# A change to a kernel

A Trainium2 kernel in raw Bass. Each change is traced through the code before it is run; then its result is given, and at the end why.

## The inputs

From the reference program:

~~~python
kernel_name = 'mk_decoder_postln_d1_seqx_r4_8e2ea2'
~~~

The reference program's inputs, by name, type and shape:

~~~text
x: float32 [32, 256, 256]
ctx_1024: float32 [32, 77, 256]
L0_attn_w_qkv: float32 [256, 768]
L0_attn_b_qkv: float32 [768]
L0_attn_w_proj: float32 [256, 256]
L0_attn_b_proj: float32 [256]
L0_xattn_w_q: float32 [256, 1024]
L0_xattn_w_k: float32 [256, 1024]
L0_xattn_w_v: float32 [256, 1024]
L0_xattn_w_o: float32 [1024, 256]
L0_ffn_k0: bool [512, 1024]
L0_ffn_k1: bool [1024, 1024]
L0_ffn_k2: bool [1024, 256]
L0_ffn_s0: float32 []
L0_ffn_s1: float32 []
L0_ffn_s2: float32 []
~~~

## The kernel

This version passes the check below. Parts that the changes do not touch are left out, as marked.

~~~python
from contextlib import ExitStack
import concourse.bass as bass
from concourse import mybir
F32 = mybir.dt.float32
F32R = mybir.dt.float32r
F16 = mybir.dt.float16
BF16 = mybir.dt.bfloat16
U8 = mybir.dt.uint8
ALU = mybir.AluOpType
ACT = mybir.ActivationFunctionType
AX_X = mybir.AxisListType.X
P = 128
MASKED = -1e30
LOWEST = -3e38
EPS = 1e-5
def nth(i, per, k):
    return i * per + k
def decoder_layer(nc, x, ctx, w_qkv, b_qkv, w_proj, b_proj, w_q, w_k, w_v, w_o, k0, k1, k2, s0, s1, s2, out):
    B, S, D = x.shape
    SK = ctx.shape[1]
    H = 16
    HD = D // H
    XD = w_q.shape[1] // H
    F = k1.shape[0]
    KD = D // P
    TB = S // P
    NP = H // 2
    KX = w_q.shape[1] // P
    KF = F // P
    R1_SCALE = 1.0 / 16
    CT = 112
# ... lines 32 to 38 stand in the diff
    ROW_M = 3 * HD
    with ExitStack() as stack:
        def sb(name, shape, dt):
            return stack.enter_context(nc.sbuf_tensor(name, shape, dt))
        def sem(name):
            return stack.enter_context(nc.semaphore(name))
# ... lines 45 to 49 left out
        wq_l = sb("wq_l", [P, KD, H * XD], F32R)
        wo_h = sb("wo_h", [P, KX, D], F32R)
        wo_l = sb("wo_l", [P, KX, D], F32R)
        w0 = sb("w0", [P, KD, F], F16)
# ... lines 54 to 70 stand in the diff
        stats = sb("stats", [P, 3, TB, 6], F32)
        mv = sb("mv", [P, 3, TB, 2], F32)
        var_eps = sb("var_eps", [P, 3, TB], F32)
        rstd = sb("rstd", [P, 3, TB], F32)
        q_st = sb("q_st", [P, NP, S], F32R)
# ... lines 76 to 78 left out
        with ExitStack() as first:
            def sb1(name, shape, dt):
                return first.enter_context(nc.sbuf_tensor(name, shape, dt))
# ... lines 82 to 91 left out
        x_in = sb("x_in", [P, TB, D], F32)
        xb = sb("xb", [P, TB, D], F32)
        xt_h = sb("xt_h", [P, KD, S], F32R)
# ... lines 95 to 103 stand in the diff
        o_l = sb("o_l", [P, KD, S], F32R)
        x1 = sb("x1", [P, TB, D], F32)
        v2 = sb("v2", [SK, H * XD], F32)
        q2 = sb("q2", [P, KX, S], F32)
        o_raw = q2[:, 0:4, :]
        o_c = q2[:, 4:6, :]
# ... lines 110 to 112 left out
        x2 = sb("x2", [P, TB, D], F32)
        x2t_h = sb("x2t_h", [P, KD, S], F16)
        x2t_l = sb("x2t_l", [P, KD, S], F16)
        r0_h = sb("r0_h", [P, KF, S], F16)
        r0_l = sb("r0_l", [P, KF, S], F16)
        r1_h = sb("r1_h", [P, KF, S], F16)
        r1_l = sb("r1_l", [P, KF, S], F16)
        y3 = sb("y3", [P, TB, D], F32)
        junk = sb("junk", [P, 2, 3 * P], BF16)
        ps = stack.enter_context(nc.psum_tensor("ps", [P, 8, 512], F32))
        w_in = [sem(f"w_in{n}") for n in range(5)]
        kb_in = [sem(f"kb_in{n}") for n in range(2)]
        small_in = sem("small_in")
        c_loaded = [sem(f"c_loaded{n}") for n in range(2)]
        k_saved = [sem(f"k_saved{n}") for n in range(4)]
        v_saved = [sem(f"v_saved{n}") for n in range(4)]
        zero_saved = sem("zero_saved")
        x_loaded = sem("x_loaded")
# ... lines 131 to 137 stand in the diff
        w_high = sem("w_high")
        w_low = sem("w_low")
        w_bin = sem("w_bin")
        coef = sem("coef")
        pe_ct, pe_k2, pe_v2 = (sem("pe_" + n) for n in "ct k2 v2".split())
        a_ct, a_k2, d_ct, d_v2 = (sem(n) for n in "a_ct a_k2 d_ct d_v2".split())
        pe_xt, pe_qk, pe_v, pe_x2t = (sem("pe_" + n) for n in "xt qk v x2t".split())
        pe_sq, pe_mt, pe_st, pe_pv, pe_pj, pe_x1t = (sem("pe_" + n) for n in "sq mt st pv pj x1t".split())
        pe_q2, pe_s2, pe_p2t, pe_o2, pe_wo = (sem("pe_" + n) for n in "q2 s2 p2t o2 wo".split())
        pe_z0, pe_z1, pe_z2 = (sem("pe_" + n) for n in "z0 z1 z2".split())
        a_xt, a_qk, a_x2t, a_nm, a_p, a_o, a_oh = (sem("a_" + n) for n in "xt qk x2t nm p o oh".split())
        a_x1t, a_q2, a_e2, a_p2t, a_o2h, a_r0, a_r1, a_y3 = (
            sem("a_" + n) for n in "x1t q2 e2 p2t o2h r0 r1 y3".split())
        d_xt, d_qk, d_v, d_x2t, d_mx, d_rc, d_on, d_ol, d_y1, d_x1, d_x1t = (
            sem("d_" + n) for n in "xt qk v x2t mx rc on ol y1 x1 x1t".split())
        d_m2, d_b2, d_s2, d_i2, d_o2l, d_y2, d_x2, d_r0, d_r1, d_y3, d_out = (
# ... lines 154 to 156 left out
        g_xb, g_p, g_p2 = sem("g_xb"), sem("g_p"), sem("g_p2")
# ... lines 158 to 163 left out
        qk_d = nc.dram_tensor("qk_scratch", [2, P, 2 * KD, S], F32, kind="Internal").ap()
# ... lines 165 to 176 left out
        def qkv_pieces(dst):
            pieces = [(stage_qkv[:, :, 2 * D:], dst[:, :, 2 * D:])]
            for kk in range(KD):
                for m in range(2 * KD):
                    src = stage_qkv[:, kk, (m // 2) * D:(m // 2 + 1) * D].rearrange("p (n e d) -> p e d n", e=2, d=HD)
# ... lines 182 to 195 left out
        def _(sp):
            def load_ctx(g):
# ... lines 198 to 200 left out
                rows = ctx_rows[TILE0[g] * CT:(TILE0[g] + n) * CT, :]
# ... lines 202 to 219 left out
            load_ctx(1)
# ... lines 221 to 228 stand in the diff
            sp.wait_ge(const_pool, N_CONST)
            sp.dma_start(zero_d, q_st[0:2, :, :].bitcast(F32)).then_inc(zero_saved, 16)
# ... lines 231 to 255 left out
            def load_keys_values(i):
                rows = bass.ds(i * SK, SK)
# ... lines 258 to 266 left out
            def head_stacks(j):
# ... lines 268 to 271 left out
                sp.dma_start(q_st[ROW_M:64 + ROW_M + 1:64, :, :].bitcast(F32), zero_d).then_inc(q_stacked, 16)
                sp.wait_ge(qk_saved, nth(j, 32, 32))
                for e in range(2):
                    src = qk_d[:, :, e, :].rearrange("a (d p) t -> (a d) p t", p=NP)
                    r = 64 * e
                    sp.dma_start(q_st[r + HD:r + 3 * HD, :, :].bitcast(F32), src).then_inc(q_stacked, 16)
                    sp.dma_start(q_st[r:r + HD, :, :].bitcast(F32), src[0:HD]).then_inc(q_stacked, 16)
                for e in range(2):
                    src = qk_d[:, :, KD + e, :].rearrange("a (d p) t -> (a d) p t", p=NP)
# ... lines 281 to 293 stand in the diff
                if more:
                    load(i + 1)
                for m in range(KD):
                    sp.wait_ge(a_o, nth(i, 2, m + 1))
                    for part, dst in ((1, s_c), (0, o_c)):
                        for e in range(2):
                            sp.dma_start(dst[64 * e:64 * e + 64, m, :], o_raw[part::2, 2 * m + e, :])\
                              .then_inc(o_packed[m], 16)
                if more:
                    head_stacks(i + 1)
# ... lines 304 to 316 stand in the diff
                attention(i, i - 2)
            attention(B - 1, B - 3, more=False)
# ... lines 319 to 322 left out
        def _(pool):
            pool.memset(ident[:], 0.0).then_inc(const_pool, 1)
            pool.wait_ge(const_pool, 1)
            pool.affine_select(out=ident[:], in_=ident[:], compare_op=ALU.not_equal, fill=1.0, base=0,
                               pattern=[[-1, P]], channel_multiplier=1).then_inc(const_pool, 1)
            pool.memset(q_st[:].bitcast(F32), 0.0).then_inc(const_pool, 1)
            pool.memset(k_bd[:].bitcast(F32), 0.0).then_inc(const_pool, 1)
            pool.memset(k2_bd[:], 0.0).then_inc(const_pool, 1)
            pool.memset(causal[:], 0.0).then_inc(const_pool, 1)
# ... lines 332 to 346 stand in the diff
            def attention(i, f, g, more=True):
# ... lines 348 to 367 stand in the diff
                pool.tensor_scalar(var_eps[:, n, :], mv[:, n, :, 1], EPS, None, ALU.add).then_inc(g_ve[n], 1)
                pool.wait_ge(g_ve[n], nth(i, 1, 1))
                pool.tensor_tensor(rstd[:, n, :], var_eps[:, n, :], minus_half[:], ALU.pow).then_inc(g_rs[n], 1)
            biased(0)
            attention(0, None, None)
            attention(1, 0, None)
# ... lines 374 to 380 stand in the diff
        def _(act):
            def split_high(job):
                act.wait_ge(w_in[job], 32 if job == 2 else 16)
                for src, dst in split_pieces(job, 0):
# ... lines 385 to 393 left out
            def keys_out(g, j):
# ... lines 395 to 399 left out
                act.activation(k_out[k % 4][:, 0:n], ps[:, 2 + k % 2, 0:n], ACT.Copy).then_inc(a_k2, 1)
            def relu(bank, r_h, pe_z, done, f, u):
                act.wait_ge(pe_z, nth(f, 4, u + 1))
                act.activation(r_h[:, 2 * u:2 * u + 2, :], ps[:, bank, :], ACT.Relu).then_inc(done, 1)
            def transposed_x(j):
                act.wait_ge(pe_xt, nth(j, 1, 1))
                act.activation(xt_h[:], ps[:, 4, :], ACT.Copy).then_inc(a_xt, 1)
            def queries_keys(j, u):
                act.wait_ge(pe_qk, nth(j, 2, u + 1))
# ... lines 409 to 417 stand in the diff
                    act.wait_ge(stored, nth(f, 16, 0))
                act.activation(y3[:], x2[:], ACT.Copy).then_inc(a_y3, 1)
            def cross_queries(i, u):
                act.wait_ge(pe_q2, nth(i, 4, u + 1))
                act.activation(q2[:, 2 * u:2 * u + 2, :], ps[:, 6 + u % 2, :], ACT.Copy).then_inc(a_q2, 1)
            def cross_exp(i, t):
                act.wait_ge(d_b2, nth(i, KX, t + 1))
                act.activation(p2[:, t], p2[:, t], ACT.Exp).then_inc(a_e2, 1)
            def cross_probs(i, t):
# ... lines 427 to 429 left out
                act.activation(p2_t[:, t % 4, :], ps[0:SK, 2 + t % 2, :], ACT.Copy).then_inc(a_p2t, 1)
# ... lines 431 to 466 stand in the diff
                act.activation(xt_h[:], ps[:, 3, :], ACT.Copy).then_inc(a_x1t, 1)
                if not first:
                    relu(1, r1_h, pe_z1, a_r1, f, 1)
# ... lines 470 to 483 left out
                cross_exp(i, 7)
# ... lines 485 to 492 stand in the diff
                cross_probs(i, 7)
                cross_output(i, 2)
# ... lines 495 to 503 stand in the diff
            split_high(0)
            split_high(1)
            ctx_high(0)
            for g in range(NG):
# ... lines 508 to 510 left out
                        ctx_high(g + 1)
# ... lines 512 to 521 stand in the diff
                attention(i, False, i - 1)
            attention(B - 1, False, B - 2, more=False)
# ... lines 524 to 530 left out
        def _(dve):
# ... lines 532 to 562 left out
            def layer_norm_apply(n, dst, y, done, i):
                dve.wait_ge(g_rs[n], nth(i, 1, 1))
                for b in range(TB):
                    dve.tensor_scalar(dst[:, b, :], y[:, b, :], mv[:, n, b, 0:1], rstd[:, n, b:b + 1],
                                      ALU.subtract, ALU.mult).then_inc(done, 1)
            def relu_low(bank, r_h, r_l, high_done, done, f, u):
                dve.wait_ge(high_done, nth(f, 4, u + 1))
                dve.scalar_tensor_tensor(r_l[:, 2 * u:2 * u + 2, :], ps[:, bank, :].rearrange("p (a t) -> p a t", a=2),
# ... lines 571 to 577 stand in the diff
                        k = 2 * h + b
                        width = (b + 1) * P
                        if not (isinstance(i, int) and i == 0 and k < 4):
                            dve.wait_ge(d_mx, nth(i, 2 * H, k - 3))
# ... lines 582 to 588 stand in the diff
                dve.wait_ge(a_xt, nth(j, 1, 1))
                dve.tensor_tensor(xt_l[:].rearrange("p a b -> p (a b)"), ps[:, 4, :],
                                  xt_h[:].rearrange("p a b -> p (a b)").bitcast(F32), ALU.subtract).then_inc(d_xt, 1)
            def queries_keys(j, m):
                dve.wait_ge(a_qk, nth(j, 4, 2 * (m // 2) + 2))
                dve.scalar_tensor_tensor(qk_l[:, m, :], ps[:, 6 + m // 2, (m % 2) * S:(m % 2 + 1) * S],
                                         bias_qk[:, m:m + 1], qk_h[:, m, :].bitcast(F32),
# ... lines 596 to 604 stand in the diff
                dve.wait_ge(d_rc, nth(i, 2, m + 1))
                dve.tensor_tensor(o_c[:, m, :], o_c[:, m, :], s_c[:, m, :], ALU.mult).then_inc(d_on, 1)
            def self_output_low(i, m):
                dve.wait_ge(a_oh, nth(i, 2, m + 1))
                dve.tensor_tensor(o_l[:, m, :], o_c[:, m, :], o_h[:, m, :].bitcast(F32), ALU.subtract).then_inc(d_ol, 1)
# ... lines 610 to 617 left out
            def cross_sum(i, t):
                dve.wait_ge(a_e2, nth(i, KX, t + 1))
                dve.tensor_reduce(sum2[:, t, :], p2[:, t], AX_X, ALU.add).then_inc(d_s2, 1)
# ... lines 621 to 623 left out
            def cross_output_low(i, u):
                dve.wait_ge(a_o2h, nth(i, 4, u + 1))
                dve.tensor_tensor(o2_l[:, 2 * u:2 * u + 2, :].rearrange("p a b -> p (a b)"), ps[:, 6 + u % 2, :],
# ... lines 627 to 634 stand in the diff
                    transposed_x2(f)
# ... lines 636 to 654 stand in the diff
                        queries_keys(i + 1, m)
                    self_values(i + 1)
                dve.wait_ge(pe_pj, nth(i, 1, 1))
                dve.tensor_tensor(x1[:].rearrange("p a b -> p (a b)"), ps[:, 4, :],
                                  xb[:].rearrange("p a b -> p (a b)"), ALU.add).then_inc(d_y1, 1)
# ... lines 660 to 667 left out
                if not first:
# ... lines 669 to 674 stand in the diff
                cross_below(i, 1)
# ... lines 676 to 681 left out
                cross_inverse(i, KX - 2)
# ... lines 683 to 707 stand in the diff
                                  x2t_h[:].rearrange("p a b -> p (a b)"), ALU.subtract).then_inc(d_x2t, 1)
            def ffn_sum(f, b):
                dve.wait_ge(a_y3, nth(f, 1, 1))
                dve.wait_ge(pe_z2, nth(f, 2, b + 1))
                dve.scalar_tensor_tensor(y3[:, b, :], ps[:, b, 0:D], ffn_coef[:, 3:4], y3[:, b, :],
                                         ALU.mult, ALU.add).then_inc(d_y3, 1)
# ... lines 714 to 720 stand in the diff
                dve.wait_ge(coef, 2)
# ... lines 722 to 761 left out
            for n in range(NP):
                self_max(0, n)
            attention(0, True, None, None)
            attention(1, False, 0, None)
# ... lines 766 to 772 stand in the diff
            layer_norm_stats(2, y3, B - 2)
            ffn_norm(B - 2)
            for u in range(4):
                relu_low(u % 2, r0_h, r0_l, a_r0, d_r0, B - 1, u)
# ... lines 777 to 783 left out
        def _(pe):
# ... lines 785 to 805 left out
            def all_values(g, j):
                m = 2 * TILE0[g] + j
                rows = slice((j // 2) * CT, (j // 2 + 1) * CT)
# ... lines 809 to 830 left out
            def tokens_by_weights(dst, a_h, a_l, b, w_h, w_l, cols):
                rows = slice(b * P, (b + 1) * P)
# ... lines 833 to 837 left out
            def layer0(f, m):
                u = m // 2
                if m == 0:
                    pe.wait_ge(a_x2t, nth(f, 1, 1))
                    pe.wait_ge(d_x2t, nth(f, 1, 1))
                if m >= 4 and m % 2 == 0:
                    pe.wait_ge(d_r0, nth(f, 4, u - 1))
                for half, x2t in enumerate((x2t_h, x2t_l)):
                    for kk in range(KD):
                        last = pe.matmul(ps[:, u % 2, (m % 2) * S:(m % 2 + 1) * S], w0[:, kk, m * P:(m + 1) * P],
                                         x2t[:, kk, :], start=half == 0 and kk == 0, stop=half == 1 and kk == KD - 1)
                if m % 2:
                    last.then_inc(pe_z0, 1)
            def layer1(f, q):
                m, part = q // 4, q % 4
# ... lines 853 to 859 left out
                for kk in (2 * part, 2 * part + 1):
                    dst = ps[:, u % 2, (m % 2) * S:(m % 2 + 1) * S]
# ... lines 862 to 865 left out
            def layer2(f, b, blocks=range(KF)):
                if b == 0 and blocks[0] == 0:
                    pe.wait_ge(d_r1, nth(f, 4, 4))
                rows = slice(b * P, (b + 1) * P)
                for kk in blocks:
                    pe.matmul(ps[:, b, 0:D], r1_h[:, kk, rows], w2[:, kk, :], start=kk == 0, stop=False)
                    last = pe.matmul(ps[:, b, 0:D], r1_l[:, kk, rows], w2[:, kk, :], start=False, stop=kk == KF - 1)
                if kk == KF - 1:
                    last.then_inc(pe_z2, 1)
# ... lines 875 to 888 stand in the diff
                    for kb in (1, 0):
# ... lines 890 to 906 stand in the diff
                transposes(x_in, 4, j, pe_xt)
            def queries_keys(j, u):
                for m in (2 * u, 2 * u + 1):
                    last = weights_by_tokens(ps[:, 6 + m // 2, (m % 2) * S:(m % 2 + 1) * S], wqkv_h, wqkv_l,
                                             slice(m * P, (m + 1) * P), xt_h, xt_l)
                    if m % 2:
                        last.then_inc(pe_qk, 1)
            def self_values(j):
                for b in range(TB):
# ... lines 916 to 925 stand in the diff
                    pe.wait_ge(a_q2, nth(i, 4, u - 1))
                for t in (2 * u, 2 * u + 1):
                    last = weights_by_tokens(ps[:, 6 + u % 2, (t % 2) * S:(t % 2 + 1) * S], wq_h, wq_l,
# ... lines 929 to 949 left out
            def cross_values(i, t):
# ... lines 951 to 957 left out
                for e in range(2):
                    last = pe.matmul(ps[64 * e:64 * e + 64, 6 + u % 2, (t % 2) * S:(t % 2 + 1) * S],
                                     v2[:, (2 * t + e) * XD:(2 * t + e + 1) * XD], p2_t[:, t % 4, e * S:(e + 1) * S],
# ... lines 961 to 966 stand in the diff
                for n, (a, w) in enumerate(((o2_h, wo_h), (o2_h, wo_l), (o2_l, wo_h))):
                    for b in range(TB):
                        last = pe.matmul(ps[:, 4 + b, 0:D], a[:, t, b * P:(b + 1) * P], w[:, t, :],
                                         start=t == 0 and n == 0, stop=t == KX - 1 and n == 2)
                if t == KX - 1:
                    last.then_inc(pe_wo, 1)
            def layer1_until(f, q0, q1):
# ... lines 974 to 1014 stand in the diff
                layer1_until(f, 0, Z_PJ)
                pe.wait_ge(a_oh, nth(i, 2, 2))
# ... lines 1017 to 1025 left out
                pe.wait_ge(ctx_loaded, nth(i, 48, 48))
                if more:
# ... lines 1028 to 1084 stand in the diff
                pe.wait_ge(d_ct, g + 1)
# ... lines 1086 to 1098 left out
            queries_keys(0, 1)
            self_values(0)
            pe.wait_ge(q_stacked, 80)
# ... lines 1102 to 1108 stand in the diff
            attention(1, 0, None)
# ... lines 1110 to 1114 left out
            pe.wait_ge(d_y3, nth(B - 2, 2, 1))
# ... lines 1116 to 1141 left out
~~~

## The check

Each version is built for the chip and then run in the instruction-level simulator with its race detector on. The run must end, and the outputs must be finite and agree with the reference within bounds. A version can fail by a data race, a semaphore race, a deadlock, NaN or inf, wrong values, a read of memory that it has not written, or a refusal by the build. The simulator fills memory that was never written with NaN and refuses most reads of bytes that still belong to an earlier tile.

## Change 1, to the kernel above

~~~diff
--- before.py
+++ after.py
@@ -32,7 +32,7 @@
     GROUPS = (4, 4, 4, 4, 3, 3)
     TILE0 = tuple(sum(GROUPS[:n]) for n in range(len(GROUPS)))
     NG = len(GROUPS)
-    N_CONST = 12
+    N_CONST = 11
     assert sum(GROUPS) * CT == B * SK
     SELF_SCALE = float(HD) ** -0.5
     CROSS_SCALE = float(XD) ** -0.5
@@ -54,17 +54,17 @@
         w1 = sb("w1", [P, KF, F], F16)
         w2 = sb("w2", [P, KF, D], F16)
         bias_qk = sb("bias_qk", [P, 2 * KD], F32)
-        bias_v = sb("bias_v", [P, TB, D], F32)
+        bias_v = sb("bias_v", [P, D], F32)
         bias_p = sb("bias_p", [P, TB, D], F32)
         ident = sb("ident", [P, P], F32)
-        causal = sb("causal", [P, 3 * P], BF16)
+        causal = sb("causal", [P, 2 * P], BF16)
         minus_half = sb("minus_half", [P, TB], F32)
         scal = sb("scal", [P, 3], F32)
         sgn = sb("sgn", [P, 2], F32)
         tmp2 = sb("tmp2", [P, 2], F32)
         ffn_coef = sb("ffn_coef", [P, 4], F32)
         row_max = sb("row_max", [P, TB, H], F32)
-        neg_max = sb("neg_max", [H, S], F32R)
+        neg_max = sb("neg_max", [H // 2, 2, S], F32R)
         max2 = sb("max2", [P, KX, 4], F32)
         sum2 = sb("sum2", [P, KX, 4], F32)
         inv2 = sb("inv2", [P, KX, 4], F32)
@@ -95,9 +95,9 @@
         xt_l = sb("xt_l", [P, KD, S], F32R)
         o2_h = sb("o2_h", [P, KX, S], F32R)
         o2_l = sb("o2_l", [P, KX, S], F32R)
-        probs = sb("probs", [P, 4, 512], F32)
+        probs = sb("probs", [P, 6, 512], F32)
         probs_flat = probs[:].rearrange("p a b -> p (a b)")
-        pr = probs_flat[:, 0:2 * 768].rearrange("p (n a b) -> p n a b", n=2, a=2)
+        pr = probs_flat[:, 0:4 * 768].rearrange("p (n a b) -> p n a b", n=4, a=2)
         qk_h = probs_flat[:, 0:4 * S].bitcast(F32R).rearrange("p (m t) -> p m t", m=4)
         qk_l = probs_flat[:, 4 * S:8 * S].bitcast(F32R).rearrange("p (m t) -> p m t", m=4)
         o_h = sb("o_h", [P, KD, S], F32R)
@@ -131,7 +131,7 @@
         ctx_loaded = sem("ctx_loaded")
         q_stacked = sem("q_stacked")
         k_stacked = sem("k_stacked")
-        max_stacked = sem("max_stacked")
+        max_stacked = [sem(f"max_stacked{n}") for n in range(2)]
         o_packed = [sem(f"o_packed{m}") for m in range(KD)]
         stored = sem("stored")
         const_pool = sem("const_pool")
@@ -221,8 +221,8 @@
             for m in range(2 * KD):
                 src = b_qkv[(m // 2) * D:(m // 2 + 1) * D].rearrange("(p e d) -> e d p", e=2, d=HD)[m % 2]
                 sp.dma_start(bias_qk[:, m:m + 1], src, allow_slow_non_contiguous=True).then_inc(small_in, 16)
+            sp.dma_start(bias_v[:], b_qkv[2 * D:3 * D].partition_broadcast(P)).then_inc(small_in, 16)
             for b in range(TB):
-                sp.dma_start(bias_v[:, b, :], b_qkv[2 * D:3 * D].partition_broadcast(P)).then_inc(small_in, 16)
                 sp.dma_start(bias_p[:, b, :], b_proj.partition_broadcast(P)).then_inc(small_in, 16)
             for n, s in enumerate((s0, s1, s2)):
                 sp.dma_start(scal[:, n:n + 1], s.partition_broadcast(P)).then_inc(small_in, 16)
@@ -281,13 +281,14 @@
                     r = 64 * e
                     sp.dma_start(k_bd[r:r + 2 * HD, :, e, :].bitcast(F32), src).then_inc(k_stacked, 16)
                     sp.dma_start(k_bd[r + 2 * HD:r + 3 * HD, :, e, :].bitcast(F32), src[0:HD]).then_inc(k_stacked, 16)
-            def stack_max(j):
-                sp.wait_ge(a_nm, nth(j, 1, 1))
+            def stack_max(j, half):
+                sp.wait_ge(a_nm, nth(j, 2, half + 1))
                 sp.wait_ge(q_stacked, nth(j, 80, 80))
                 for e in range(2):
-                    sp.dma_start(q_st[64 * e + ROW_M:64 * e + ROW_M + 1, :, :].bitcast(F32),
-                                 neg_max[e::2, :].bitcast(F32)).then_inc(max_stacked, 16)
+                    sp.dma_start(q_st[64 * e + ROW_M:64 * e + ROW_M + 1, 4 * half:4 * half + 4, :].bitcast(F32),
+                                 neg_max[e::2, half, :].bitcast(F32)).then_inc(max_stacked[half], 16)
             def attention(i, g, first=False, more=True):
+                stack_max(i, 1)
                 if not first:
                     sp.wait_ge(pe_o2, nth(i, KX, 0))
                 load_keys_values(i)
@@ -304,13 +305,13 @@
                 if g is not None:
                     store(g)
                 if more:
-                    stack_max(i + 1)
+                    stack_max(i + 1, 0)
             def store(f):
                 sp.wait_ge(d_out, nth(f, 2, 2))
                 sp.dma_start(out_rows[bass.ds(f * S, S), :].rearrange("(b p) d -> p b d", p=P), y3[:])\
                   .then_inc(stored, 16)
             head_stacks(0)
-            stack_max(0)
+            stack_max(0, 0)
             attention(0, None, first=True)
             attention(1, None)
             with sp.Fori(2, B - 1) as i:
@@ -332,15 +333,13 @@
             pool.memset(minus_half[:], -0.5).then_inc(const_pool, 1)
             pool.memset(v[:], 1.0).then_inc(const_pool, 1)
             pool.wait_ge(const_pool, 8)
-            for c in (0, 2):
-                tri = causal[:, c * P:(c + 1) * P]
-                pool.affine_select(out=tri, in_=tri, compare_op=ALU.is_ge, fill=MASKED, base=0,
-                                   pattern=[[-1, P]], channel_multiplier=1).then_inc(const_pool, 1)
-            pool.wait_ge(const_pool, 10)
+            pool.affine_select(out=causal[:, P:], in_=causal[:, P:], compare_op=ALU.is_ge, fill=MASKED, base=0,
+                               pattern=[[-1, P]], channel_multiplier=1).then_inc(const_pool, 1)
+            pool.wait_ge(const_pool, 9)
             for e in range(2):
                 pool.memset(k_bd[64 * e + 32:64 * e + 64, :, e, :].bitcast(F32), 1.0).then_inc(const_pool, 1)
-                pool.wait_ge(const_pool, 11 + e)
-            pool.wait_ge(small_in, 16 * 11)
+                pool.wait_ge(const_pool, 10 + e)
+            pool.wait_ge(small_in, 16 * 10)
             def biased(j):
                 pool.wait_ge(x_loaded, nth(j, 16, 16))
                 pool.tensor_tensor(xb[:], x_in[:], bias_p[:], ALU.add).then_inc(g_xb, 1)
@@ -348,20 +347,19 @@
                 for n in range(NP):
                     pool.wait_ge(a_p, nth(i, NP, n + 1))
                     pool.sem_inc(passed_pool, 1)
-                    diag = pr[:, n % 2, :, 0:2 * P].rearrange("p a (b q) -> p a b q", b=2)
+                    diag = pr[:, n % 4, :, 0:2 * P].rearrange("p a (b q) -> p a b q", b=2)
                     pool.affine_select(out=diag, in_=diag, compare_op=ALU.is_ge, fill=0.0, base=0,
                                        pattern=[[0, 2], [0, 2], [1, P]], channel_multiplier=-1).then_inc(g_p, 1)
-                    if n == 0 and f is not None:
-                        inverse_deviation(1, f)
-                    if n == NP - 1 and g is not None:
-                        inverse_deviation(2, g)
+                if more:
+                    biased(i + 1)
+                if g is not None:
+                    inverse_deviation(2, g)
                 inverse_deviation(0, i)
-                if more:
-                    biased(i + 1)
                 for t in range(KX):
                     pool.wait_ge(d_i2, nth(i, KX, t + 1))
                     pool.tensor_tensor(p2[:, t], p2[:, t], inv2[:, t, :].unsqueeze(2).to_broadcast([P, 4, SK]),
                                        ALU.mult).then_inc(g_p2, 1)
+                inverse_deviation(1, i)
             def inverse_deviation(n, i):
                 pool.wait_ge(d_ag[n], nth(i, 2, 2))
                 pool.sem_inc(passed_pool, 1)
@@ -374,7 +372,6 @@
             with pool.Fori(2, B - 1) as i:
                 attention(i, i - 1, i - 2)
             attention(B - 1, B - 2, B - 3, more=False)
-            inverse_deviation(1, B - 1)
             inverse_deviation(2, B - 2)
             inverse_deviation(2, B - 1)
         @block.scalar
@@ -409,9 +406,10 @@
                 for m in (2 * u, 2 * u + 1):
                     act.activation(qk_h[:, m, :], ps[:, 6 + u, (m % 2) * S:(m % 2 + 1) * S], ACT.Identity,
                                    bias=bias_qk[:, m:m + 1]).then_inc(a_qk, 1)
-            def negated_max(j):
-                act.wait_ge(pe_mt, nth(j, 1, 1))
-                act.activation(neg_max[:], ps[0:H, 2, 0:S], ACT.Copy, scale=-1.0).then_inc(a_nm, 1)
+            def negated_max(j, half):
+                act.wait_ge(pe_mt, nth(j, 2, half + 1))
+                src = (ps[0:H // 2, 5, S:2 * S], ps[0:H // 2, 2, 0:S])[half]
+                act.activation(neg_max[:, half, :], src, ACT.Copy, scale=-1.0).then_inc(a_nm, 1)
             def residual(f, first_f):
                 act.wait_ge(d_x2, nth(f, 2, 2))
                 if not first_f:
@@ -431,36 +429,46 @@
             def cross_output(i, u):
                 act.wait_ge(pe_o2, nth(i, KX, 2 * u + 2))
                 act.activation(o2_h[:, 2 * u:2 * u + 2, :], ps[:, 6 + u % 2, :], ACT.Copy).then_inc(a_o2h, 1)
+            def self_probs(i, n):
+                act.wait_ge(pe_st, nth(i, NP, n + 1))
+                if n >= 4:
+                    act.wait_ge(pe_pv, nth(i, 4, n // 2 - 1))
+                b = 4 + 2 * (n % 2)
+                act.activation(pr[:, n % 4, :, :], ps[:, b:b + 2, P:512], ACT.Exp, scale=SELF_SCALE).then_inc(a_p, 1)
+            def self_output(i, m):
+                act.wait_ge(pe_pv, nth(i, 4, 2 * m + 2))
+                act.activation(o_raw[:, 2 * m:2 * m + 2, :], ps[:, 2 + m, :], ACT.Copy).then_inc(a_o, 1)
+            def self_output_high(i, m):
+                act.wait_ge(d_on, nth(i, 2, m + 1))
+                act.activation(o_h[:, m, :], o_c[:, m, :], ACT.Copy).then_inc(a_oh, 1)
             def attention(i, first, f, first_f=False, more=True):
-                for n in range(NP):
-                    act.wait_ge(pe_st, nth(i, NP, n + 1))
-                    if n >= 2:
-                        act.wait_ge(pe_pv, nth(i, NP, n - 1))
-                    b = 4 + 2 * (n % 2)
-                    act.activation(pr[:, n % 2, :, :], ps[:, b:b + 2, P:512], ACT.Exp, scale=SELF_SCALE)\
-                       .then_inc(a_p, 1)
-                    if n == 3 and not first:
-                        transposed_x2(f)
-                    if n == 6 and not first:
-                        relu(0, r0_h, pe_z0, a_r0, f, 0)
-                    if n == NP - 1 and more:
-                        transposed_x(i + 1)
-                    if n in (5, NP - 1):
-                        m = n // (NP - 1)
-                        act.wait_ge(pe_pv, nth(i, NP, 4 * m + 4))
-                        act.activation(o_raw[:, 2 * m:2 * m + 2, :], ps[:, 2 + m, :], ACT.Copy).then_inc(a_o, 1)
+                self_probs(i, 0)
+                negated_max(i, 1)
+                for n in range(1, 5):
+                    self_probs(i, n)
+                if not first:
+                    transposed_x2(f)
+                self_probs(i, 5)
+                self_output(i, 0)
+                self_probs(i, 6)
+                if not first:
+                    relu(0, r0_h, pe_z0, a_r0, f, 0)
+                self_probs(i, 7)
+                if more:
+                    transposed_x(i + 1)
+                self_output(i, 1)
                 if not first:
                     relu(1, r0_h, pe_z0, a_r0, f, 1)
+                self_output_high(i, 0)
+                if not first:
                     relu(0, r0_h, pe_z0, a_r0, f, 2)
-                act.wait_ge(d_on, nth(i, 2, 1))
-                act.activation(o_h[:, 0, :], o_c[:, 0, :], ACT.Copy).then_inc(a_oh, 1)
+                if more:
+                    queries_keys(i + 1, 0)
                 if not first:
                     relu(1, r0_h, pe_z0, a_r0, f, 3)
                 if more:
-                    queries_keys(i + 1, 0)
                     queries_keys(i + 1, 1)
-                act.wait_ge(d_on, nth(i, 2, 2))
-                act.activation(o_h[:, 1, :], o_c[:, 1, :], ACT.Copy).then_inc(a_oh, 1)
+                self_output_high(i, 1)
                 if not first:
                     relu(0, r1_h, pe_z1, a_r1, f, 0)
                 act.wait_ge(pe_x1t, nth(i, 1, 1))
@@ -485,8 +493,6 @@
                 cross_probs(i, 3)
                 cross_output(i, 0)
                 cross_probs(i, 4)
-                if not first:
-                    relu(0, r1_h, pe_z1, a_r1, f, 2)
                 cross_probs(i, 5)
                 cross_output(i, 1)
                 cross_probs(i, 6)
@@ -495,9 +501,11 @@
                 cross_output(i, 3)
                 if not first:
                     residual(f, first_f)
+                    relu(0, r1_h, pe_z1, a_r1, f, 2)
+                if more:
+                    negated_max(i + 1, 0)
+                if not first:
                     relu(1, r1_h, pe_z1, a_r1, f, 3)
-                if more:
-                    negated_max(i + 1)
             def transposed_x2(f):
                 act.wait_ge(pe_x2t, nth(f, 1, 1))
                 act.activation(x2t_h[:], ps[:, 0, :], ACT.Copy).then_inc(a_x2t, 1)
@@ -512,10 +520,10 @@
                 if g < 3:
                     split_high(g + 2)
             transposed_x(0)
-            act.wait_ge(small_in, 16 * 11)
+            act.wait_ge(small_in, 16 * 10)
             queries_keys(0, 0)
             queries_keys(0, 1)
-            negated_max(0)
+            negated_max(0, 0)
             attention(0, True, None)
             attention(1, False, 0, first_f=True)
             with act.Fori(2, B - 1) as i:
@@ -571,7 +579,7 @@
                                          0.0, r_h[:, 2 * u:2 * u + 2, :], ALU.max, ALU.subtract).then_inc(done, 1)
             def self_max(i, n):
                 dve.wait_ge(pe_sq, nth(i, NP, n + 1))
-                bank = 2 + 4 * (n % 2)
+                bank = 0 if n < 2 else 2 + 4 * (n % 2)
                 for e in range(2):
                     h = 2 * n + e
                     for b in range(TB):
@@ -582,7 +590,7 @@
                         dve.sem_inc(passed_dve, 1)
                         dve.tensor_tensor_reduce(out=junk[:, e, b * P:b * P + width],
                                                  in0=ps[:, bank + b, e * width:(e + 1) * width],
-                                                 in1=causal[:, b * P:b * P + width], scale=1.0, scalar=LOWEST,
+                                                 in1=causal[:, (1 - b) * P:], scale=1.0, scalar=LOWEST,
                                                  op0=ALU.add, op1=ALU.max, accum_out=row_max[:, b, h:h + 1])\
                            .then_inc(d_mx, 1)
             def transposed_x(j):
@@ -596,9 +604,9 @@
                                          ALU.add, ALU.subtract).then_inc(d_qk, 1)
             def self_values(j):
                 dve.wait_ge(pe_v, nth(j, 1, 1))
-                dve.tensor_tensor(v[:, :, :, 0::2].rearrange("p b h d -> p (b h) d"),
-                                  ps[:, 5, :].rearrange("p (m d) -> p m d", d=HD),
-                                  bias_v[:].rearrange("p b (h d) -> p (b h) d", d=HD), ALU.add).then_inc(d_v, 1)
+                dve.tensor_tensor(v[:, :, :, 0::2], ps[:, 5, :].rearrange("p (b h d) -> p b h d", b=TB, d=HD),
+                                  bias_v[:].rearrange("p (h d) -> p h d", d=HD).unsqueeze(1).to_broadcast([P, TB, H, HD]),
+                                  ALU.add).then_inc(d_v, 1)
             def self_output(i, m):
                 dve.wait_ge(o_packed[m], nth(i, 64, 64))
                 dve.reciprocal(s_c[:, m, :], s_c[:, m, :]).then_inc(d_rc, 1)
@@ -627,8 +635,6 @@
                                   o2_h[:, 2 * u:2 * u + 2, :].rearrange("p a b -> p (a b)").bitcast(F32),
                                   ALU.subtract).then_inc(d_o2l, 1)
             def attention(i, first, f, g, more=True):
-                if not first:
-                    layer_norm_apply(1, x2, x2, d_x2, f)
                 if g is not None:
                     ffn_sum(g, 0)
                 if not first:
@@ -636,19 +642,19 @@
                 if g is not None:
                     ffn_sum(g, 1)
                     layer_norm_stats(2, y3, g)
+                self_output(i, 0)
                 if not first:
                     relu_low(0, r0_h, r0_l, a_r0, d_r0, f, 0)
                 if more:
                     transposed_x(i + 1)
                 if not first:
                     relu_low(1, r0_h, r0_l, a_r0, d_r0, f, 1)
-                self_output(i, 0)
+                self_output_low(i, 0)
                 if not first:
                     relu_low(0, r0_h, r0_l, a_r0, d_r0, f, 2)
-                self_output_low(i, 0)
+                self_output(i, 1)
                 if not first:
                     relu_low(1, r0_h, r0_l, a_r0, d_r0, f, 3)
-                self_output(i, 1)
                 self_output_low(i, 1)
                 if more:
                     for m in range(4):
@@ -669,6 +675,8 @@
                     relu_low(1, r1_h, r1_l, a_r1, d_r1, f, 1)
                 if g is not None:
                     ffn_norm(g)
+                if more:
+                    self_max(i + 1, 0)
                 cross_max(i, 0)
                 cross_below(i, 0)
                 cross_max(i, 1)
@@ -683,25 +691,33 @@
                 cross_sum(i, KX - 1)
                 cross_output_low(i, 0)
                 cross_inverse(i, KX - 1)
-                if not first:
-                    relu_low(0, r1_h, r1_l, a_r1, d_r1, f, 2)
+                if more:
+                    self_max(i + 1, 1)
                 cross_output_low(i, 1)
                 cross_output_low(i, 2)
                 cross_output_low(i, 3)
                 if more:
-                    for n in range(6):
-                        self_max(i + 1, n)
+                    self_max(i + 1, 2)
                 if not first:
                     dve.wait_ge(a_y3, nth(f, 1, 1))
                 dve.wait_ge(pe_wo, nth(i, 1, 1))
                 dve.tensor_tensor(x2[:], ps[:, 4:6, 0:D], x1[:], ALU.add).then_inc(d_y2, 1)
                 if more:
-                    for n in range(6, NP):
-                        self_max(i + 1, n)
-                if not first:
-                    relu_low(1, r1_h, r1_l, a_r1, d_r1, f, 3)
+                    self_max(i + 1, 3)
                 dve.wait_ge(d_y2, nth(i, 1, 1))
                 layer_norm_stats(1, x2, i)
+                if more:
+                    self_max(i + 1, 4)
+                    self_max(i + 1, 5)
+                layer_norm_apply(1, x2, x2, d_x2, i)
+                if more:
+                    self_max(i + 1, 6)
+                if not first:
+                    relu_low(0, r1_h, r1_l, a_r1, d_r1, f, 2)
+                if more:
+                    self_max(i + 1, 7)
+                if not first:
+                    relu_low(1, r1_h, r1_l, a_r1, d_r1, f, 3)
             def transposed_x2(f):
                 dve.wait_ge(a_x2t, nth(f, 1, 1))
                 dve.tensor_tensor(x2t_l[:].rearrange("p a b -> p (a b)"), ps[:, 0, :],
@@ -714,7 +730,7 @@
             def ffn_norm(f):
                 layer_norm_apply(2, y3, y3, d_out, f)
             def coefficients():
-                dve.wait_ge(small_in, 16 * 11)
+                dve.wait_ge(small_in, 16 * 10)
                 dve.tensor_scalar(tmp2[:], scal[:, 0:2], 0.0, None, ALU.is_lt).then_inc(coef, 1)
                 dve.wait_ge(coef, 1)
                 dve.scalar_tensor_tensor(sgn[:], scal[:, 0:2], 0.0, tmp2[:], ALU.is_gt, ALU.subtract).then_inc(coef, 1)
@@ -766,7 +782,6 @@
             with dve.Fori(2, B - 1) as i:
                 attention(i, False, i - 1, i - 2)
             attention(B - 1, False, B - 2, B - 3, more=False)
-            layer_norm_apply(1, x2, x2, d_x2, B - 1)
             ffn_sum(B - 2, 0)
             transposed_x2(B - 1)
             ffn_sum(B - 2, 1)
@@ -875,14 +890,20 @@
             def transposed_x2(f):
                 pe.wait_ge(d_x2, nth(f, 2, 2))
                 transposes(x2, 0, f, pe_x2t)
-            def scores_by_query(i, n):
-                if n >= 2:
+            def scores_by_query(i, n, f=None):
+                if n == 0 and f is not None:
+                    pe.wait_ge(d_r1, nth(f, 4, 2))
+                if n == 1:
+                    pe.wait_ge(d_mx, nth(i, 2 * H, 4))
+                if n >= 4:
                     pe.wait_ge(d_mx, nth(i, 2 * H, 4 * (n - 1)))
-                bank = 2 + 4 * (n % 2)
+                bank = 0 if n < 2 else 2 + 4 * (n % 2)
                 pe.matmul(ps[:, bank, 0:2 * P], q_st[:, n, 0:P], k_bd[:, n, :, 0:P], start=True, stop=True)
                 pe.matmul(ps[:, bank + 1, :], q_st[:, n, P:S], k_bd[:, n, :, :], start=True, stop=True)\
                   .then_inc(pe_sq, 1)
             def scores_by_key(i, n):
+                if n % 4 == 0:
+                    pe.wait_ge(max_stacked[n // 4], nth(i, 32, 32))
                 if n >= 2:
                     pe.wait_ge(a_p, nth(i, NP, n - 1))
                 for e in range(2):
@@ -890,17 +911,16 @@
                         last = pe.matmul(ps[:, 4 + 2 * (n % 2) + e, (1 - kb) * S:(2 - kb) * S],
                                          k_bd[:, n, e, kb * P:(kb + 1) * P], q_st[:, n, :], start=True, stop=True)
                 last.then_inc(pe_st, 1)
-            def values(i, n):
-                pe.wait_ge(g_p, nth(i, NP, n + 1))
-                for e in range(2):
-                    h = 2 * n + e
-                    g, j = h // 4, h % 4
-                    c = (g % 2) * S
-                    rows = slice(32 * j, 32 * j + 32)
-                    pe.matmul(ps[rows, 2 + g // 2, c:c + S], v[:, 0, h, :], pr[:, n % 2, e, P:3 * P],
-                              start=True, stop=False)
-                    last = pe.matmul(ps[rows, 2 + g // 2, c + P:c + S], v[:, 1, h, :], pr[:, n % 2, e, 0:P],
-                                     start=False, stop=True)
+            def values(i, g):
+                pe.wait_ge(g_p, nth(i, NP, 2 * g + 2))
+                if g == 0:
+                    pe.wait_ge(a_nm, nth(i, 2, 2))
+                c = (g % 2) * S
+                for b in range(TB):
+                    for j in range(4):
+                        src = pr[:, (2 * g + j // 2) % 4, j % 2, (1 - b) * P:(3 - 2 * b) * P]
+                        last = pe.matmul(ps[32 * j:32 * j + 32, 2 + g // 2, c + b * P:c + S], v[:, b, 4 * g + j, :], src,
+                                         start=b == 0, stop=b == 1)
                 last.then_inc(pe_pv, 1)
             def transposed_inputs(j):
                 pe.wait_ge(x_loaded, nth(j, 16, 16))
@@ -916,10 +936,11 @@
                     last = tokens_by_weights(ps[:, 5, b * D:(b + 1) * D], xt_h, xt_l, b, wqkv_h, wqkv_l,
                                              slice(2 * D, 3 * D))
                 last.then_inc(pe_v, 1)
-            def transposed_max(j):
-                pe.wait_ge(d_mx, nth(j, 2 * H, 2 * H))
+            def transposed_max(j, half):
+                pe.wait_ge(d_mx, nth(j, 2 * H, H * (half + 1)))
+                dst = (ps[0:H // 2, 5, S:2 * S], ps[0:H // 2, 2, 0:S])[half]
                 for b in range(TB):
-                    last = pe.transpose(ps[0:H, 2, b * P:(b + 1) * P], row_max[:, b, :], ident[:])
+                    last = pe.transpose(dst[:, b * P:(b + 1) * P], row_max[:, b, 8 * half:8 * half + 8], ident[:])
                 last.then_inc(pe_mt, 1)
             def cross_queries(i, u):
                 if u >= 2:
@@ -961,6 +982,8 @@
                                      start=True, stop=True)
                 last.then_inc(pe_o2, 1)
             def cross_projection(i, t):
+                if t == 0:
+                    pe.wait_ge(d_b2, nth(i, KX, KX))
                 if t % 2 == 0:
                     pe.wait_ge(a_o2h, nth(i, 4, t // 2 + 1))
                     pe.wait_ge(d_o2l, nth(i, 4, t // 2 + 1))
@@ -974,41 +997,54 @@
                 if f is not None:
                     for q in range(q0, q1):
                         layer1(f, q)
-            Z_PJ, Z_LN, Z_XT = 5, 14, 18
+            Z_PJ, Z_LN, Z_XT = 4, 13, 16
             def attention(i, f, g, more=True):
-                pe.wait_ge(max_stacked, nth(i, 32, 32))
-                pe.wait_ge(a_nm, nth(i, 1, 1))
-                for n in range(NP + 1):
-                    if n == 1 and f is not None:
-                        pe.wait_ge(d_y2, nth(f, 1, 1))
-                    if n < NP:
-                        scores_by_key(i, n)
-                    if n == 3 and f is not None:
-                        if g is not None:
-                            pe.wait_ge(d_y3, nth(g, 2, 1))
-                        transposed_x2(f)
-                    if n in (0, 1, 2, 4) and g is not None:
-                        part = n - n // 4
+                def filler2(part):
+                    if g is not None:
                         layer2(g, part // 2, range(4 * (part % 2), 4 * (part % 2) + 4))
-                    if n == 7 and g is not None:
-                        pe.wait_ge(d_y3, nth(g, 2, 2))
-                    if n == NP and more:
-                        pe.wait_ge(a_p, nth(i, NP, NP - 1))
-                        transposed_inputs(i + 1)
-                    if n >= 5 and f is not None:
-                        layer0(f, n - 5)
-                    if n >= 1:
-                        values(i, n - 1)
+                def filler0(m):
+                    if f is not None:
+                        layer0(f, m)
                 if f is not None:
-                    layer0(f, 4)
-                    layer0(f, 5)
+                    pe.wait_ge(d_y2, nth(f, 1, 1))
+                scores_by_key(i, 0)
+                transposed_max(i, 1)
+                scores_by_key(i, 1)
+                filler2(0)
+                scores_by_key(i, 2)
+                filler2(1)
+                scores_by_key(i, 3)
+                values(i, 0)
+                filler2(2)
+                scores_by_key(i, 4)
+                if f is not None:
+                    if g is not None:
+                        pe.wait_ge(d_y3, nth(g, 2, 1))
+                    transposed_x2(f)
+                scores_by_key(i, 5)
+                filler2(3)
+                values(i, 1)
+                filler0(0)
+                scores_by_key(i, 6)
+                filler0(1)
+                scores_by_key(i, 7)
+                values(i, 2)
+                if more:
+                    pe.wait_ge(a_p, nth(i, NP, NP - 1))
+                    transposed_inputs(i + 1)
+                if g is not None:
+                    pe.wait_ge(d_y3, nth(g, 2, 2))
+                filler0(2)
+                filler0(3)
+                values(i, 3)
+                filler0(4)
+                filler0(5)
                 if more:
                     pe.wait_ge(a_xt, nth(i + 1, 1, 1))
                     pe.wait_ge(d_xt, nth(i + 1, 1, 1))
                     queries_keys(i + 1, 0)
-                if f is not None:
-                    layer0(f, 6)
-                    layer0(f, 7)
+                filler0(6)
+                filler0(7)
                 if more:
                     queries_keys(i + 1, 1)
                     self_values(i + 1)
@@ -1028,57 +1064,69 @@
                     pe.wait_ge(d_qk, nth(i + 1, 4, 4))
                     pe.wait_ge(d_v, nth(i + 1, 1, 1))
                 cross_queries(i, 0)
+                if more:
+                    pe.wait_ge(q_stacked, nth(i + 1, 80, 80))
+                    pe.wait_ge(k_stacked, nth(i + 1, 64, 64))
+                    scores_by_query(i + 1, 0, f)
                 cross_queries(i, 1)
                 cross_scores(i, 0)
                 cross_scores(i, 1)
                 cross_queries(i, 2)
-                layer1_until(f, 18, 19)
                 cross_scores(i, 2)
-                layer1_until(f, 19, 20)
                 cross_scores(i, 3)
                 cross_queries(i, 3)
-                layer1_until(f, 20, 21)
                 cross_scores(i, 4)
-                layer1_until(f, 21, 22)
                 cross_transposes(i, 0)
                 cross_scores(i, 5)
-                layer1_until(f, 22, 23)
                 cross_transposes(i, 1)
                 cross_scores(i, 6)
-                layer1_until(f, 23, 24)
                 cross_transposes(i, 2)
                 cross_values(i, 0)
                 cross_scores(i, 7)
+                if more:
+                    scores_by_query(i + 1, 1)
                 cross_transposes(i, 3)
                 cross_values(i, 1)
                 cross_transposes(i, 4)
                 cross_values(i, 2)
                 cross_transposes(i, 5)
                 cross_values(i, 3)
+                cross_projection(i, 0)
                 cross_transposes(i, 6)
                 cross_values(i, 4)
+                cross_projection(i, 1)
                 cross_transposes(i, 7)
                 cross_values(i, 5)
+                cross_projection(i, 2)
                 cross_values(i, 6)
+                cross_projection(i, 3)
                 cross_values(i, 7)
-                if more:
-                    pe.wait_ge(q_stacked, nth(i + 1, 80, 80))
-                    pe.wait_ge(k_stacked, nth(i + 1, 64, 64))
-                for t in range(KX):
-                    cross_projection(i, t)
-                    if more and t == 3:
-                        scores_by_query(i + 1, 0)
-                    if more and t == 6:
-                        scores_by_query(i + 1, 1)
-                layer1_until(f, 24, 26)
-                for n in range(2, NP):
-                    if more:
-                        scores_by_query(i + 1, n)
-                    if n < 7:
-                        layer1_until(f, 24 + n, 25 + n)
-                layer1_until(f, 31, 32)
-                if more:
-                    transposed_max(i + 1)
+                cross_projection(i, 4)
+                cross_projection(i, 5)
+                if more:
+                    scores_by_query(i + 1, 2)
+                cross_projection(i, 6)
+                cross_projection(i, 7)
+                if more:
+                    scores_by_query(i + 1, 3)
+                    if f is not None:
+                        pe.wait_ge(d_mx, nth(i + 1, 2 * H, 8))
+                layer1_until(f, 16, 19)
+                if more:
+                    scores_by_query(i + 1, 4)
+                layer1_until(f, 19, 22)
+                if more:
+                    scores_by_query(i + 1, 5)
+                layer1_until(f, 22, 24)
+                if more:
+                    transposed_max(i + 1, 0)
+                layer1_until(f, 24, 25)
+                if more:
+                    scores_by_query(i + 1, 6)
+                layer1_until(f, 25, 28)
+                if more:
+                    scores_by_query(i + 1, 7)
+                layer1_until(f, 28, 32)
             ctx_transposes(0)
             for g in range(NG):
                 pe.wait_ge(a_ct, g + 1)
@@ -1102,7 +1150,7 @@
             pe.wait_ge(k_stacked, 64)
             for n in range(NP):
                 scores_by_query(0, n)
-            transposed_max(0)
+            transposed_max(0, 0)
             pe.wait_ge(w_low, 5)
             pe.wait_ge(w_bin, 5)
             attention(0, None, None)
~~~

### Trace

1. Hunks in order, no judgement.
- `N_CONST` goes 12 to 11. `bias_v` becomes [P, D], `causal` [P, 2P], `neg_max` [8, 2, S], `probs` 6x512 words, `pr` four slots. `max_stacked` becomes two semaphores.
- SP: one `bias_v` load; `stack_max(j, half)`, half 1 at the head of `attention`.
- Pool: one `affine_select` on `causal`; `small_in` 160; `pr` slot n % 4; `biased(i + 1)` and `inverse_deviation` calls moved (`xb`, `var_eps`, `rstd`).
- ACT: `negated_max` in halves from bank 5 columns 256:512 and bank 2; `self_probs` and `self_output` split out; relu and residual reordered.
- DVE: `self_max` pairs 0 and 1 in banks 0/1; broadcast `bias_v`; `layer_norm_apply(1, ...)` moved to the end of the same iteration.
- PE: `scores_by_query`, `values(i, g)`, `transposed_max(j, half)` and the whole interleaving; `Z_*` constants.

2. Constants. Is the Pool count right? The increments are ident 1, select 2, q_st 3, k_bd 4, k2_bd 5, causal 6, minus_half 7, v 8, the select 9, and the two `k_bd` memsets 10 and 11. The waits 9, 10, 11 match. `small_in` has 4 `bias_qk`, 1 `bias_v`, 2 `bias_p` and 3 `scal`, which is 10, so 160 matches. The widths agree with KD = 2, D = S = 256, HD = 16.

3. Causal. `causal[:, (1 - b) * P:]` gives 128 columns of triangle for b = 0, and 128 zeros plus the triangle for b = 1. Widths P and 2P match `in0`. This closes.

4. Maximum halves. `transposed_max(i + 1, 0)` writes bank 5. Could DVE still read bank 5 for `x2`? It waits for `d_mx` at 16 of the iteration, met by `self_max(i + 1, 3)`, which DVE issues after `tensor_tensor(x2[:], ps[:, 4:6, 0:D], ...)`. VectorE is strict FIFO, and that sum precedes it. ACT's read of bank 5 precedes `scores_by_key(i + 1, 0)` by `a_nm`, the DMA and `max_stacked[0]`. Half 1 in bank 2 waits for `d_mx` 32, and `values(i, 0)` waits for `a_nm` of `nth(i, 2, 2)`. Both close. The `q_st` writes touch pairs 0:4 or 4:8, and pairs 4:8 are awaited at n = 4.

5. Banks 0/1. Can `scores_by_query(i + 1, 0)` hit live FFN sums? It waits for `d_r1` `nth(f, 4, 2)`. `Z_XT = 16` ends layer 1 after q = 15, which is u = 1. u = 2 starts at q = 16, after a `d_mx` wait of 8 for pairs 0 and 1. This closes.

6. Probabilities. Four slots end at 4 * 768 = 3072 = 6 * 512. Pair 4 rewrites slot 0 after `pe_pv` 1, pair 6 rewrites slot 2 after `pe_pv` 2. `values` reads slots 0,1 for g = 0 and 2,3 for g = 1. For b = 0 the source is P:3P, and for b = 1 it is 0:P onto c + P:c + S. `start` for each j touches only its own 32-partition quadrant. The Trainium skill says that the clear covers the bank times the quadrants written, so interleaving four j values is safe. `qk_h` reuses these bytes only after ACT waited for `pe_pv` 4 in `self_output(i, 1)`. This closes.

7. Pool reordering. `biased(j)` is shown whole:
`pool.wait_ge(x_loaded, nth(j, 16, 16))`
`pool.tensor_tensor(xb[:], x_in[:], bias_p[:], ALU.add).then_inc(g_xb, 1)`.
There is one `xb` buffer. Its reader is DVE: after `dve.wait_ge(pe_pj, nth(i, 1, 1))` it computes `x1` from `ps[:, 4, :]` and `xb[:]`, incrementing `d_y1`.
In the old order Pool called `inverse_deviation(0, i)` first, whose `pool.wait_ge(d_ag[0], ...)` is met from the statistics of `x1` of iteration i. That wait held the rewrite of `xb` behind the DVE read. The new order is `if more: biased(i + 1)`, then `inverse_deviation(2, g)`, then `inverse_deviation(0, i)`. Does another wait replace it?

8. First trip, i = 0. Pool waits for `a_p` 1 to 8 and runs the eight selects, then waits for `x_loaded` 32. `g` is None, but even where it is not, that call comes after the write. `a_p` 8 is the exponential of pair 7, which precedes `values(0, 3)`, the output packing for m = 1 and the projection; none of it follows the `x1` sum.
Could `x_loaded` of block 1 itself come only after the `x1` sum of block 0? PE calls `transposed_inputs(1)`, which waits for `x_loaded` `nth(1, 16, 16)`, before `values(0, 3)`. The projection of block 0 follows `pe.wait_ge(a_oh, nth(i, 2, 2))`, and ACT's `self_output_high` follows the packed outputs, which need `values(0, 3)`. So `x_loaded` 32 must be met before `pe_pj` 1 can be. SP also calls `load(i + 1)` before its `a_o` waits. The load cannot be held behind the `x1` read without stopping PE.
Pool can therefore write `xb` for block 1 while nothing orders DVE's read for block 0. In ordinary timing the write even lands first, giving block 0 the residual of block 1. A middle trip, i = 5, is the same: `biased(6)` waits for `x_loaded` 112 only, and DVE reads block 5's sum after `pe_pj` 6. The last trip has `more=False` and no such write.

9. The neighbouring moves. `inverse_deviation(1, i)` now ends Pool's iteration, after all `g_p2`; DVE issues the statistics of `x2` in that same iteration and then `layer_norm_apply(1, ..., i)`. Its `d_x2` is needed by PE and ACT only in the next iteration. ACT's residual for f = i - 1 is signalled before DVE rewrites `x2`, by the `a_y3` wait. PE pair 5 needs `d_mx` 16, pair 6 needs 20 and pair 7 needs 24, all met from DVE work already free to run. No cycle appears in the printed lines.

10. Space. Growth is 4096 + 1024 - 1024 - 256 = 3840 bytes per partition. Several tensors are in lines left out, so no total can be formed.

11. Weighing. The missing order on `xb` between Pool's `biased(i + 1)` and DVE's `x1` sum of block i exists on every schedule and is present from iteration 0. The wrong residual is its consequence, and a race detector should report the access pair first. An SBUF overflow remains a small possibility. The forecast is a data race on `xb`.

Verdict before the run: it fails with a data race (chance of passing: 4 in 100).

### Result

The version failed with a data race.

~~~text
RaceCondition: Single-core race (core 0)
READ(xb) without proper synchronization with prior op WRITE(xb) which is Pool instruction #26, but this READ is only synchronized with Pool instructions through #25.
Prior Instruction I-561 :  PL TensorTensor wait:S[x_loaded]>=32 out=[dt.float32@xb_set:[[512, 128], [1, 512]]] in=[dt.float32@x_in_set:[[512, 128], [1, 512]], dt.float32@bias_p_set:[[512, 128], [1, 512]]] op=AluOpType.add  update:S[g_xb]++1
Current Instruction I-1844 : DVE TensorTensor wait:S[pe_pj]>=1 out=[dt.float32@x1_set:[[512, 128], [1, 512]]] in=[dt.float32@ps_set+2048:[[4096, 128], [1, 512]], dt.float32@xb_set:[[512, 128], [1, 512]]] op=AluOpType.add  update:S[d_y1]++1
~~~

## Trying a fix

Steps 7 and 8 found this. Pool #26, I-561 with x_loaded>=32, is `biased(1)`; DVE I-1844 with pe_pj>=1 reads `xb` for block 0. Calling `inverse_deviation(0, i)` first restores the order: its `d_ag[0]` wait follows that read.

~~~diff
--- before.py
+++ after.py
@@ -351,9 +351,9 @@
                     pool.affine_select(out=diag, in_=diag, compare_op=ALU.is_ge, fill=0.0, base=0,
                                        pattern=[[0, 2], [0, 2], [1, P]], channel_multiplier=-1).then_inc(g_p, 1)
-                if more:
-                    biased(i + 1)
                 if g is not None:
                     inverse_deviation(2, g)
                 inverse_deviation(0, i)
+                if more:
+                    biased(i + 1)
                 for t in range(KX):
                     pool.wait_ge(d_i2, nth(i, KX, t + 1))
~~~

Pool rewrites `xb` only after the `d_ag[0]` wait, which rests on statistics of the finished `x1`. The write still precedes all `g_p2` increments, so the next block's read stays behind it as before the change. No count or space changes, and no cycle appears, since PE needs only `x_loaded` for block i + 1. The main risk is a second fault in the reordered banks or left-out lines that this race hid. Chance of passing: 82 in 100.

The patched version passed the check.

The run confirms that the order restored on `xb` is enough and that no second fault stops this check; the patched version was not run on a chip. The patch cures the fault. It gives up the early refill: `biased(i + 1)` again waits for the statistics of block i, while the rest of the change stays. That `d_ag[0]` follows the `xb` read was stated as fact, but the statistics lines are left out. What supports it is that this version passes, and that the starting kernel, with the same order of these calls, passes too.

## Why change 1 failed

The rule comes from the code: one buffer may be refilled only after the reader of its old contents has finished, and a wait for the new input shows that only if its signal follows that reader.

Before the change, `inverse_deviation(0, i)` stood ahead of the refill. Its wait on `d_ag[0]` likely follows the `x1` sum, but the statistics lines are left out.

A chip would be harmed too (not run): block 0 could take block 1's residual, because the Trainium skill says engines synchronise only through semaphores.

The trace in hindsight. The forecast of the trace was right. Steps 7 and 8 decided it, and they hold: they found the single `xb`, the lost wait and the exact pair. The counts also hold: 11 constants, `small_in` 160, four slots of 768 filling 3072 words, and 3840 bytes of growth.

Step 7 rested on left-out lines for `d_ag[0]`. Step 8's "In ordinary timing the write even lands first" was a guess that the message bears out for block 0.

The pass of the patched version, with the same sizes and PE order, settles steps 9 and 10 for this check: no deadlock and no SBUF overflow. The overflow was only a doubt.

To carry over. When a refill of a single buffer is moved earlier on its engine, list the waits it used to stand behind and check that some wait, kept or new, still follows the old contents' last reader; a wait for the new input does so only if its signal follows that reader.
